# Moving the next batch's normalisation steps on the Vector engine relative to the per-group softmax shift, with their positions in the last body retuned

A Trainium2 kernel in raw Bass, reviewed for correctness before it was run.

## The reference

~~~python
import numpy as np
import jax
import jax.numpy as jnp
def _softmax(x, axis=-1):
    return jax.nn.softmax(x, axis=axis)
def _gelu(x):
    return jax.nn.gelu(x, approximate=True)
def _silu(x):
    return jax.nn.silu(x)
def _sigmoid(x):
    return jax.nn.sigmoid(x)
def _layernorm(x, axis=-1, eps=1e-5):
    m = jnp.mean(x, axis=axis, keepdims=True)
    v = jnp.var(x, axis=axis, keepdims=True)
    return (x - m) / jnp.sqrt(v + eps)
def _scatter_add(tgt, idx, src, axis=0):
    return tgt.at[idx].add(src)
def _segment_sum(src, seg, n):
    return jax.ops.segment_sum(src, seg, n)
kernel_name = 'mk_conv_preact_d1_conv_nhwc128_34a615'
def setup_inputs(seed: int = 0):
    np.random.seed(seed)
    _w = jnp.asarray
    def _rec_inputs():
        import jax
        import jax.numpy as jnp
        _gk = jax.random.key(seed)
        x = -1.904e-05 + 0.9999 * jax.random.normal(jax.random.fold_in(_gk, 1), (8, 200, 288, 128), jnp.float32)
        return x
    x = _rec_inputs()
    def _L0_conv_setup():
        import jax, jax.numpy as jnp
        import numpy as np
        B, N, L, D, K = (8, 200, 288, 128, 128)
        key = jax.random.key(seed)
        ks = jax.random.split(key, 6)
        s = 1.0 / np.sqrt(D)
        return {'X': jax.random.normal(ks[0], (B, N, L, D), dtype=jnp.float32), 'pattern': jax.random.normal(ks[1], (K, D), dtype=jnp.float32), 'Wq': jax.random.normal(ks[2], (D, D), dtype=jnp.float32) * s, 'bq': jax.random.normal(ks[3], (D,), dtype=jnp.float32) * s, 'Wk': jax.random.normal(ks[4], (D, D), dtype=jnp.float32) * s, 'bk': jax.random.normal(ks[5], (D,), dtype=jnp.float32) * s}
    _L0_conv_all = _L0_conv_setup()
    _L0_conv_in = {k: v for k, v in _L0_conv_all.items() if k in ('pattern', 'Wq', 'bq', 'Wk', 'bk', )}
    del _L0_conv_all
    return {
        "x": x,
        "L0_conv_pattern": _L0_conv_in["pattern"],
        "L0_conv_Wq": _L0_conv_in["Wq"],
        "L0_conv_bq": _L0_conv_in["bq"],
        "L0_conv_Wk": _L0_conv_in["Wk"],
        "L0_conv_bk": _L0_conv_in["bk"],
    }
def reference(x, L0_conv_pattern, L0_conv_Wq, L0_conv_bq, L0_conv_Wk, L0_conv_bk):
    import jax
    import jax.numpy as jnp
    def _L0_conv_ref(X, pattern, Wq, bq, Wk, bk):
        import jax, jax.numpy as jnp
        import numpy as np
        B, N, L, D, K = (8, 200, 288, 128, 128)
        pat_k = pattern @ Wk.T + bk
        qry = jnp.einsum('bnld,ed->bnle', X, Wq) + bq
        temperature = jnp.sqrt(jnp.asarray(D, dtype=X.dtype))
        weight = jnp.einsum('kd,bnld->bnlk', pat_k, qry) / temperature
        weight = jax.nn.softmax(weight, axis=3)
        w_X = jnp.einsum('bnlk,kd->bnld', weight, pattern)
        return w_X
    def _gn(v, G=32, eps=1e-5):
        B_, H_, W_, C_ = v.shape
        g = v.reshape(B_, H_, W_, G, C_ // G)
        m = jnp.mean(g, axis=(1, 2, 4), keepdims=True)
        s = jnp.var(g, axis=(1, 2, 4), keepdims=True)
        return ((g - m) / jnp.sqrt(s + eps)).reshape(v.shape)
    def _ln_c(v, eps=1e-6):
        m = jnp.mean(v, axis=-1, keepdims=True)
        s = jnp.var(v, axis=-1, keepdims=True)
        return (v - m) / jnp.sqrt(s + eps)
    def _ln_t(v, eps=1e-5):
        m = jnp.mean(v, axis=-1, keepdims=True)
        s = jnp.var(v, axis=-1, keepdims=True)
        return (v - m) / jnp.sqrt(s + eps)
    def _to_tokens(v):
        B_, H_, W_, C_ = v.shape
        return v.reshape(B_, H_ * W_, C_)
    def _from_tokens(t, like):
        return t.reshape(like.shape)
    x = x + _L0_conv_ref(_gn(x), L0_conv_pattern, L0_conv_Wq, L0_conv_bq, L0_conv_Wk, L0_conv_bk)
    return x
_drawn_inputs = setup_inputs
def setup_inputs(seed=0):
    import zlib
    import numpy as np
    out = dict(_drawn_inputs(seed))
    spreads = {}
    factors = {'L0_conv_bq': 4.64, 'L0_conv_bk': 8.0}
    for name, (base, spread) in spreads.items():
        noise = np.random.default_rng([zlib.crc32(name.encode()), seed]).standard_normal(out[name].shape)
        drawn = base * np.exp(spread * noise) if base else spread * noise
        out[name] = jnp.asarray(drawn.astype(out[name].dtype))
    for name, factor in factors.items():
        out[name] = (out[name] * factor).astype(out[name].dtype)
    return out
~~~

## The kernel before

This version passed the check below.

~~~python
from contextlib import ExitStack
import concourse.bass as bass
from concourse import mybir
ALU = mybir.AluOpType
ACT = mybir.ActivationFunctionType
F32 = mybir.dt.float32
AX_X = mybir.AxisListType.X
P = 128
TILES = 3
GROUP_CHUNK = 3
CHUNK_T = TILES * GROUP_CHUNK
CHUNKS = 10
BODY = GROUP_CHUNK * CHUNKS
SLAB_CHUNKS = 5
SLAB_T = CHUNK_T * SLAB_CHUNKS
SLAB_BUFS = 5
RESIDENT = 4
RES_CHUNKS = RESIDENT * SLAB_CHUNKS
RES_BODIES = RES_CHUNKS // CHUNKS
NG = 32
EPS = 1e-5
XBUFS = CHUNKS
REFILL_LAG = 9
RING = 3
BANKS = 2
LOWEST = -3.0e38
LEAD = 4
def program(nc, x, pattern, Wq, bq, Wk, bk, out):
    B, H, W_, C = x.shape
    K = pattern.shape[0]
    assert C == P and K == P
    tokens = H * W_
    batch_t = tokens // P
    batch_chunks = batch_t // CHUNK_T
    bodies = batch_chunks // CHUNKS
    slabs = batch_chunks // SLAB_CHUNKS
    assert batch_t == bodies * CHUNKS * CHUNK_T and slabs == 2 * SLAB_BUFS and RES_BODIES * CHUNKS == RES_CHUNKS
    assert tokens == P * batch_t
    all_bodies = B * bodies
    CW = C // NG
    W1 = C + 1
    inv_sqrt_d = float(C) ** -0.5
    half_count = SLAB_T * CW // 2
    means = slabs * 2
    x_chunks = x.rearrange("b h w c -> (b h w c)").rearrange("(n p f) -> n p f", p=P, f=CHUNK_T * C)
    out_chunks = out.rearrange("b h w c -> (b h w c)").rearrange("(n p f) -> n p f", p=P, f=CHUNK_T * C)
    with ExitStack() as ctx:
        def sb(name, shape, dt=F32):
            return ctx.enter_context(nc.sbuf_tensor(name, shape, dt))
        def sem(name):
            return ctx.enter_context(nc.semaphore(name))
        slab = sb("slab", [P, SLAB_BUFS, SLAB_CHUNKS, CHUNK_T * C])
        x_sb = sb("x_sb", [P, XBUFS, CHUNK_T * C])
        xT_sb = sb("xT_sb", [P, RING, TILES * P])
        shift_sb = sb("shift_sb", [P, RING, TILES * K])
        top = sb("top", [P, RING, TILES])
        prob_sb = sb("prob_sb", [P, RING, TILES * P])
        y_sb = sb("y_sb", [P, RING, TILES * C])
        rsum = sb("rsum", [P, RING, TILES])
        ident = sb("ident", [P, P])
        mean_w = sb("mean_w", [P, P])
        pat_aug = sb("pat_aug", [P, W1])
        Wq_sb = sb("Wq_sb", [P, C])
        Wk_sb = sb("Wk_sb", [P, C])
        bq_sb = sb("bq_sb", [P, 1])
        bk_sb = sb("bk_sb", [P, 1])
        WkT_sb = sb("WkT_sb", [P, P])
        patT_sb = sb("patT_sb", [P, P])
        patkT_sb = sb("patkT_sb", [P, K])
        A_sb = sb("A_sb", [P, K])
        bias_c = sb("bias_c", [P, K])
        M_sb = sb("M_sb", [P, 2, K])
        bias_sb = sb("bias_sb", [P, K])
        stats = sb("stats", [P, NG, slabs, 6])
        mean_sum = sb("mean_sum", [P, NG])
        dev = sb("dev", [P, NG, means])
        dev2 = sb("dev2", [P, NG, means])
        spread = sb("spread", [P, NG, means])
        spread_sum = sb("spread_sum", [P, NG])
        by_channel = sb("by_channel", [P, 2, NG, CW])
        neg_mean = sb("neg_mean", [P, 1])
        var_eps = sb("var_eps", [P, 1])
        minus_half = sb("minus_half", [P, 1])
        part_weight = sb("part_weight", [P, NG])
        rstd = sb("rstd", [P, 1])
        def banks(name):
            return ctx.enter_context(nc.psum_tensor(name, [P, BANKS, 512], F32))
        xT_ps = banks("xT_ps")
        logit_ps = banks("logit_ps")
        turn_ps = banks("turn_ps")
        mix_ps = banks("mix_ps")
        x_turned = sem("x_turned")
        x_cols = sem("x_cols")
        logits_ready = sem("logits_ready")
        maxed = sem("maxed")
        shifted = sem("shifted")
        logits_turned = sem("logits_turned")
        probs = sem("probs")
        mixed = sem("mixed")
        recips = sem("recips")
        scaled = sem("scaled")
        added = sem("added")
        per_group = [x_turned, x_cols, logits_ready, maxed, shifted, logits_turned,
                     probs, mixed, recips, scaled, added]
        x_loaded = [sem(f"x_loaded{i}") for i in range(XBUFS)]
        out_stored = [sem(f"out_stored{i}") for i in range(2)]
        slab_loaded = [sem(f"slab_loaded{i}") for i in range(SLAB_BUFS)]
        slab_used = sem("slab_used")
        consts_loaded = sem("consts_loaded")
        pool_const = sem("pool_const")
        vec_const = sem("vec_const")
        set_pe = sem("set_pe")
        set_dve = sem("set_dve")
        norm_pe = sem("norm_pe")
        norm_dve = sem("norm_dve")
        norm_pool = sem("norm_pool")
        block = ctx.enter_context(nc.Block())
        def done(g):
            return g + 1 + LEAD
        def work_chunk(a):
            return batch_chunks - RES_CHUNKS + a if a < RES_CHUNKS else a - RES_CHUNKS
        def x_place(a):
            if a < RES_CHUNKS:
                return slab[:, (slabs - RESIDENT + a // SLAB_CHUNKS) % SLAB_BUFS, a % SLAB_CHUNKS, :]
            return x_sb[:, a % XBUFS, :]
        def x_columns(it, k):
            cols = slice(k % GROUP_CHUNK * TILES * C, (k % GROUP_CHUNK + 1) * TILES * C)
            return x_place(first_chunk(it) + k // GROUP_CHUNK)[:, cols]
        def first_chunk(it):
            return it * CHUNKS if isinstance(it, int) and it < RES_BODIES else RES_CHUNKS
        def batch_at(b, it, k):
            return b + 1 if k >= BODY and isinstance(it, int) and it == bodies - 1 else b
        def slab_landed(b, j):
            return (b * (slabs // SLAB_BUFS) + j // SLAB_BUFS + 1) * 16 * SLAB_CHUNKS
        def steps(n, first, count, stages):
            for k in range(first, first + count):
                for f, lag in stages:
                    if k >= lag:
                        f(n, k - lag)
        def drain_steps(n, stages):
            for k in range(BODY, BODY + max(lag for _, lag in stages)):
                for f, lag in stages:
                    if k - lag < BODY:
                        f(n, k - lag)
        def all_batches(eng, fill, unrolled, stages, drain_stages=None):
            def first_bodies(b, unrolled, ahead):
                for it in range(unrolled):
                    steps(b * bodies + it, fill, BODY, stages(b, it, ahead))
                if unrolled < bodies - 1:
                    with eng.Fori(unrolled, bodies - 1) as it:
                        steps(b * bodies + it, fill, BODY, stages(b, it, ahead))
            steps(0, 0, fill, stages(0, 0, False))
            with eng.Fori(0, B - 1) as b:
                first_bodies(b, unrolled, True)
                steps(b * bodies + (bodies - 1), fill, BODY, stages(b, bodies - 1, True))
            first_bodies(B - 1, min(unrolled, RES_BODIES), False)
            last = stages(B - 1, bodies - 1, False)
            steps(all_bodies - 1, fill, BODY - fill, last)
            drain_steps(all_bodies - 1, drain_stages or last)
        def tile(ap, buf, t, width=P, step=P):
            return ap[:, buf, t * step:t * step + width]
        NORM_PE, NORM_DVE, NORM_POOL = 3, 9, 4
        MEAN_AT, MOMENTS_AT, BIAS_AT = 24, 27, BODY
        SPARE = TILES * K
        @block.sync
        def _(sp):
            for dst, src in ((Wk_sb[:, :], Wk), (pat_aug[:, 0:C], pattern), (Wq_sb[:, :], Wq),
                             (bq_sb[:, :], bq.rearrange("(p a) -> p a", a=1)),
                             (bk_sb[:, :], bk.rearrange("(p a) -> p a", a=1))):
                sp.dma_start(dst, src).then_inc(consts_loaded, 16)
            def load_piece(b, j, i):
                sp.dma_start(slab[:, j % SLAB_BUFS, i, :],
                             x_chunks[b * batch_chunks + (j * SLAB_CHUNKS + i)]).then_inc(slab_loaded[j % SLAB_BUFS], 16)
            def load_slab(b, j):
                for i in range(SLAB_CHUNKS):
                    load_piece(b, j, i)
            def load_again(b, i):
                sp.dma_start(x_sb[:, i % XBUFS, :], x_chunks[b * batch_chunks + i]).then_inc(x_loaded[i % XBUFS], 16)
            for j in range(SLAB_BUFS):
                load_slab(0, j)
            for j in range(SLAB_BUFS, slabs):
                sp.wait_ge(slab_used, j - SLAB_BUFS + 1)
                load_slab(0, j)
            for i in range(XBUFS):
                load_again(0, i)
            sp.wait_ge(slab_used, SLAB_BUFS + 1)
            load_slab(1, 0)
            with_work = {2: (1, 5), 3: (1, 6), 4: (1, 7), 5: (1, 8), 6: (1, 9), 7: (2, 0)}
            def wait_stored(b, a):
                sp.wait_ge(out_stored[a % 2], (b * (batch_chunks // 2) + (a // 2 + 1)) * 16)
            def refill(b, a, ahead):
                if a < RES_CHUNKS:
                    if ahead:
                        load_piece(b + 1, 1 + a // SLAB_CHUNKS, a % SLAB_CHUNKS)
                else:
                    nxt = a - RES_CHUNKS + XBUFS
                    if nxt < batch_chunks - RES_CHUNKS:
                        load_again(b, nxt)
                    elif ahead:
                        load_again(b + 1, nxt - (batch_chunks - RES_CHUNKS))
            def batch(b, ahead):
                for a in range(batch_chunks):
                    sp.wait_ge(added, done(b * (bodies * BODY) + (a * GROUP_CHUNK + GROUP_CHUNK - 1)))
                    sp.dma_start(out_chunks[b * batch_chunks + work_chunk(a)],
                                 x_place(a)).then_inc(out_stored[a % 2], 16)
                    step, j = with_work.get(a // SLAB_CHUNKS, (B, 0))
                    if step <= ahead:
                        if a % SLAB_CHUNKS == 0:
                            sp.wait_ge(slab_used, (b + step) * slabs + (j - SLAB_BUFS + 1))
                        load_piece(b + step, j, a % SLAB_CHUNKS)
                    if a > 0:
                        wait_stored(b, a - 1)
                        refill(b, a - 1, ahead)
                wait_stored(b, batch_chunks - 1)
                refill(b, batch_chunks - 1, ahead)
            with sp.Fori(0, B - 2) as b:
                batch(b, 2)
            batch(B - 2, 1)
            batch(B - 1, 0)
        @block.gpsimd
        def _(pool):
            for s in per_group:
                pool.sem_inc(s, LEAD)
            pool.memset(part_weight[:, :], 1.0 / half_count).then_inc(pool_const, 1)
            pool.memset(ident[:, :], 0.0).then_inc(pool_const, 1)
            pool.memset(mean_w[:, :], 1.0 / (P * means)).then_inc(pool_const, 1)
            pool.memset(minus_half[:, :], -0.5).then_inc(pool_const, 1)
            pool.wait_ge(pool_const, 4)
            pool.affine_select(out=ident[:, :], in_=ident[:, :], compare_op=ALU.not_equal, fill=1.0,
                               base=0, pattern=[[-1, P]], channel_multiplier=1).then_inc(pool_const, 1)
            def own_variances(b):
                pool.wait_ge(norm_dve, b * NORM_DVE + 1)
                own = stats[:, :, :, :].rearrange("p g s (h f) -> p g (s h) f", f=3)[:, :, :, 2]
                weight = part_weight[:, :].unsqueeze(2).broadcast_to((P, NG, means))
                pool.tensor_tensor(spread[:, :, :], own, weight, ALU.mult).then_inc(norm_pool, 1)
            def squares(b):
                pool.wait_ge(norm_dve, b * NORM_DVE + 3)
                pool.tensor_tensor(dev2[:, :, :], dev[:, :, :], dev[:, :, :], ALU.mult).then_inc(norm_pool, 1)
            def both(b):
                pool.wait_ge(norm_pool, b * NORM_POOL + 2)
                pool.tensor_tensor(spread[:, :, :], spread[:, :, :], dev2[:, :, :], ALU.add).then_inc(norm_pool, 1)
            def inverse_std(b):
                pool.wait_ge(norm_dve, b * NORM_DVE + 7)
                pool.tensor_tensor(rstd[:, :], var_eps[:, :], minus_half[:, :], ALU.pow).then_inc(norm_pool, 1)
            norm = {MEAN_AT - 4: [own_variances], MEAN_AT - 3: [squares, both], MOMENTS_AT - 4: [inverse_std]}
            def body(b, it, ahead):
                n = b * bodies + it
                for k in range(BODY):
                    for f in norm.get(k, ()) if ahead else ():
                        f(b + 1)
                    pool.wait_ge(scaled, done(n * BODY + k))
                    pool.tensor_tensor(x_columns(it, k), x_columns(it, k), y_sb[:, k % RING, :],
                                       ALU.add).then_inc(added, 1)
            def batch(b, ahead):
                for it in range(RES_BODIES):
                    body(b, it, False)
                with pool.Fori(RES_BODIES, bodies - 1) as it:
                    body(b, it, False)
                body(b, bodies - 1, ahead)
            for fs in norm.values():
                for f in fs:
                    f(0)
            with pool.Fori(0, B - 1) as b:
                batch(b, True)
            batch(B - 1, False)
        @block.scalar
        def _(act):
            def evacuate_x(n, k):
                g = n * BODY + k
                act.wait_ge(x_turned, done(g))
                act.wait_ge(logits_ready, done(g - RING))
                act.activation(xT_sb[:, k % RING, :], xT_ps[:, k % BANKS, 0:TILES * P],
                               ACT.Copy).then_inc(x_cols, 1)
            def exponential(n, k):
                g = n * BODY + k
                act.wait_ge(logits_turned, done(g))
                act.wait_ge(mixed, done(g - RING))
                act.activation(prob_sb[:, k % RING, :], turn_ps[:, k % BANKS, 0:TILES * P],
                               ACT.Exp).then_inc(probs, 1)
            def scale(n, k):
                g = n * BODY + k
                act.wait_ge(recips, done(g))
                act.wait_ge(added, done(g - RING))
                for t in range(TILES):
                    last = act.activation(tile(y_sb, k % RING, t), tile(mix_ps, k % BANKS, t, C, W1),
                                          ACT.Copy, scale=rsum[:, k % RING, t:t + 1])
                last.then_inc(scaled, 1)
            stages = [(evacuate_x, 0), (scale, 4), (exponential, 2)]
            all_batches(act, 4, 0, lambda b, it, ahead: stages)
        @block.vector
        def _(dve):
            dve.memset(pat_aug[:, C:W1], 1.0).then_inc(vec_const, 1)
            dve.wait_ge(set_pe, 1)
            dve.tensor_copy(WkT_sb[:, :], xT_ps[:, 0, 0:P]).then_inc(set_dve, 1)
            dve.tensor_copy(patT_sb[:, :], xT_ps[:, 0, P:2 * P]).then_inc(set_dve, 1)
            dve.wait_ge(set_pe, 2)
            dve.tensor_scalar(patkT_sb[:, :], logit_ps[:, 0, 0:K], bk_sb[:, 0:1], None, ALU.add).then_inc(set_dve, 1)
            dve.wait_ge(set_pe, 3)
            dve.tensor_scalar(A_sb[:, :], turn_ps[:, 0, 0:K], inv_sqrt_d, None, ALU.mult).then_inc(set_dve, 1)
            dve.tensor_scalar(bias_c[:, :], turn_ps[:, 0, K:2 * K], inv_sqrt_d, None, ALU.mult).then_inc(set_dve, 1)
            def slab_stats(buf, j, group):
                view = slab[:, buf].rearrange("p i (t g e) -> p (i t) g e", g=NG, e=CW)
                return dve.bn_stats(stats[:, group, j, :], view[:, :, group, :])
            RECIP_LAG = 3
            def normalisation(b):
                step = [0]
                def link(ins):
                    step[0] += 1
                    ins.then_inc(norm_dve, 1)
                    dve.wait_ge(norm_dve, b * NORM_DVE + step[0])
                def by_channels(i, s):
                    link(dve.tensor_copy(by_channel[:, i], s[:, :].unsqueeze(2).broadcast_to((P, NG, CW))))
                part = stats[:, :, :, :].rearrange("p g s (h f) -> p g (s h) f", f=3)
                def sum_of_means():
                    dve.wait_ge(slab_used, (b + 1) * slabs)
                    link(dve.tensor_reduce(mean_sum[:, :], part[:, :, :, 1], AX_X, ALU.add))
                    by_channels(0, mean_sum)
                def deviations():
                    dve.wait_ge(norm_pe, b * NORM_PE + 1)
                    mean = logit_ps[:, MEAN_AT % BANKS, SPARE:SPARE + NG].unsqueeze(2).broadcast_to((P, NG, means))
                    link(dve.tensor_tensor(dev[:, :, :], part[:, :, :, 1], mean, ALU.subtract))
                def sum_of_squares():
                    dve.wait_ge(norm_pool, b * NORM_POOL + 3)
                    link(dve.tensor_reduce(spread_sum[:, :], spread[:, :, :], AX_X, ALU.add))
                    by_channels(1, spread_sum)
                def moments():
                    dve.wait_ge(norm_pe, b * NORM_PE + 2)
                    got = logit_ps[:, MOMENTS_AT % BANKS, SPARE:SPARE + 2]
                    link(dve.tensor_scalar(neg_mean[:, :], got[:, 0:1], -1.0, None, ALU.mult))
                    link(dve.tensor_scalar(var_eps[:, :], got[:, 1:2], EPS, None, ALU.add))
                def scale_rows():
                    dve.wait_ge(norm_pool, (b + 1) * NORM_POOL)
                    link(dve.tensor_scalar(M_sb[:, b % 2, :], A_sb[:, :], rstd[:, 0:1], None, ALU.mult))
                def bias():
                    dve.wait_ge(norm_pe, b * NORM_PE + 3)
                    link(dve.tensor_tensor(bias_sb[:, :], logit_ps[:, BIAS_AT % BANKS, SPARE:SPARE + K],
                                           bias_c[:, :], ALU.add))
                return {MEAN_AT - 2: [sum_of_means], MEAN_AT: [deviations], MOMENTS_AT - 1: [sum_of_squares],
                        MOMENTS_AT: [moments], BIAS_AT - 1: [scale_rows], BIAS_AT: [bias]}
            def shift(n, k, between=()):
                g = n * BODY + k
                dve.wait_ge(logits_ready, done(g))
                for f in between:
                    f()
                if k >= RECIP_LAG:
                    reciprocal(n, k - RECIP_LAG)
                for t in range(TILES):
                    own = tile(logit_ps, k % BANKS, t)
                    last = dve.tensor_tensor_reduce(own, own, bias_sb[:, :], 1.0, LOWEST, ALU.add, ALU.max,
                                                    top[:, k % RING, t:t + 1])
                last.then_inc(maxed, 1)
                dve.wait_ge(maxed, done(g))
                dve.wait_ge(logits_turned, done(g - RING))
                dve.tensor_tensor(shift_sb[:, k % RING, :].rearrange("p (t k) -> p t k", t=TILES),
                                  logit_ps[:, k % BANKS, 0:TILES * K].rearrange("p (t k) -> p t k", t=TILES),
                                  top[:, k % RING, :].unsqueeze(2).broadcast_to((P, TILES, K)),
                                  ALU.subtract).then_inc(shifted, 1)
            def reciprocal(n, k):
                g = n * BODY + k
                dve.wait_ge(mixed, done(g))
                dve.wait_ge(scaled, done(g - RING))
                sums = mix_ps[:, k % BANKS, 0:TILES * W1].rearrange("p (t c) -> p t c", t=TILES)[:, :, C]
                dve.reciprocal(rsum[:, k % RING, :], sums).then_inc(recips, 1)
            stats_at = [0] + [j * GROUP_CHUNK * SLAB_CHUNKS + REFILL_LAG for j in range(1, RESIDENT)]
            even_from = RESIDENT * GROUP_CHUNK * SLAB_CHUNKS + REFILL_LAG
            stats_end = (bodies - 1) * BODY + MEAN_AT - 2 - RECIP_LAG
            stats_at += [even_from + (stats_end - even_from) * i // (slabs - RESIDENT)
                         for i in range(slabs - RESIDENT + 1)]
            def stages(b, it, ahead):
                norm = normalisation(b + 1) if ahead and it == bodies - 1 else {}
                def statistics(_, k):
                    at = it * BODY + (k - RECIP_LAG)
                    if at >= stats_end:
                        return
                    j = max(i for i in range(slabs) if stats_at[i] <= at)
                    begin, span = stats_at[j], stats_at[j + 1] - stats_at[j]
                    if at == begin:
                        dve.wait_ge(slab_loaded[j % SLAB_BUFS], slab_landed(b + 1, j))
                    for group in range((at - begin) * NG // span, (at - begin + 1) * NG // span):
                        last = slab_stats(j % SLAB_BUFS, j, group)
                        if group == NG - 1:
                            last.then_inc(slab_used, 1)
                def shift_and_norm(n, k):
                    shift(n, k, norm.get(k, ()))
                return [(shift_and_norm, 0)] + ([(statistics, 0)] if ahead else [])
            with dve.Fori(0, slabs // SLAB_BUFS) as h:
                for buf in range(SLAB_BUFS):
                    dve.wait_ge(slab_loaded[buf], 16 * SLAB_CHUNKS * (h + 1))
                    for group in range(NG):
                        last = slab_stats(buf, h * SLAB_BUFS + buf, group)
                    last.then_inc(slab_used, 1)
            for fs in normalisation(0).values():
                for f in fs:
                    f()
            all_batches(dve, RECIP_LAG, bodies - 1, stages, [(reciprocal, RECIP_LAG)])
        @block.tensor
        def _(pe):
            pe.wait_ge(consts_loaded, 16 * 5)
            pe.wait_ge(pool_const, 5)
            pe.wait_ge(vec_const, 1)
            pe.transpose(xT_ps[:, 0, 0:P], Wk_sb[:, :], ident[:, :])
            pe.transpose(xT_ps[:, 0, P:2 * P], pat_aug[:, 0:C], ident[:, :]).then_inc(set_pe, 1)
            pe.wait_ge(set_dve, 2)
            pe.matmul(logit_ps[:, 0, 0:K], WkT_sb[:, :], patT_sb[:, :], start=True, stop=True).then_inc(set_pe, 1)
            pe.wait_ge(set_dve, 3)
            pe.matmul(turn_ps[:, 0, 0:K], Wq_sb[:, :], patkT_sb[:, :], start=True, stop=True)
            pe.matmul(turn_ps[:, 0, K:2 * K], bq_sb[:, :].broadcast_to((P, P)), patkT_sb[:, :],
                      start=True, stop=True).then_inc(set_pe, 1)
            pe.wait_ge(set_dve, 5)
            def norm_product(b, k):
                if k == MEAN_AT:
                    pe.wait_ge(norm_dve, b * NORM_DVE + 1)
                    pe.matmul(logit_ps[:, k % BANKS, SPARE:SPARE + NG], mean_w[:, :], mean_sum[:, :],
                              start=True, stop=True).then_inc(norm_pe, 1)
                if k == MOMENTS_AT:
                    pe.wait_ge(norm_dve, b * NORM_DVE + 5)
                    for i in range(2):
                        last = pe.matmul(logit_ps[:, k % BANKS, SPARE + i:SPARE + i + 1],
                                         by_channel[:, i].rearrange("p g e -> p (g e)"),
                                         mean_w[:, 0:1], start=True, stop=True)
                    last.then_inc(norm_pe, 1)
                if k == BIAS_AT:
                    pe.wait_ge(norm_dve, b * NORM_DVE + 8)
                    pe.matmul(logit_ps[:, k % BANKS, SPARE:SPARE + K], neg_mean[:, :].broadcast_to((P, P)),
                              M_sb[:, b % 2, :], start=True, stop=True).then_inc(norm_pe, 1)
            def turn_x(n, k, b, it):
                if k >= BODY:
                    k_next, k = k, k - BODY
                    b, it = (b + 1, 0) if isinstance(it, int) and it == bodies - 1 else (b, it + 1)
                    g = n * BODY + k_next
                else:
                    g = n * BODY + k
                if first_chunk(it) == RES_CHUNKS and k % GROUP_CHUNK == 0:
                    pe.wait_ge(x_loaded[k // GROUP_CHUNK], (b * (bodies - RES_BODIES) + (it - (RES_BODIES - 1))) * 16)
                pe.wait_ge(x_cols, done(g - BANKS))
                x_now = x_columns(it, k)
                for t in range(TILES):
                    last = pe.transpose(tile(xT_ps, k % BANKS, t), x_now[:, t * C:(t + 1) * C], ident[:, :])
                last.then_inc(x_turned, 1)
            def logits(n, k, b, next_batch=None):
                g = n * BODY + k
                pe.wait_ge(x_cols, done(g))
                pe.wait_ge(shifted, done(g - BANKS))
                if next_batch is not None:
                    norm_product(next_batch, k)
                for t in range(TILES):
                    last = pe.matmul(tile(logit_ps, k % BANKS, t), tile(xT_sb, k % RING, t), M_sb[:, b % 2, :],
                                     start=True, stop=True)
                last.then_inc(logits_ready, 1)
            def turn_logits(n, k):
                g = n * BODY + k
                pe.wait_ge(shifted, done(g))
                pe.wait_ge(probs, done(g - BANKS))
                for t in range(TILES):
                    last = pe.transpose(tile(turn_ps, k % BANKS, t), tile(shift_sb, k % RING, t), ident[:, :])
                last.then_inc(logits_turned, 1)
            def mix(n, k):
                g = n * BODY + k
                pe.wait_ge(probs, done(g))
                pe.wait_ge(scaled, done(g - BANKS))
                for t in range(TILES):
                    last = pe.matmul(tile(mix_ps, k % BANKS, t, W1, W1), tile(prob_sb, k % RING, t), pat_aug[:, :],
                                     start=True, stop=True)
                last.then_inc(mixed, 1)
            def stages(b, it, ahead):
                carried = b + 1 if ahead and isinstance(it, int) and it == bodies - 1 else None
                return [(lambda n, k: turn_x(n, k, b, it), 0), (lambda n, k: logits(n, k, batch_at(b, it, k), carried), 1),
                        (turn_logits, 2), (mix, 3)]
            for k in (MEAN_AT, MOMENTS_AT, BIAS_AT):
                norm_product(0, k)
            pe.wait_ge(norm_dve, NORM_DVE)
            all_batches(pe, 3, RES_BODIES, stages)
_INS = ['x', 'L0_conv_pattern', 'L0_conv_Wq', 'L0_conv_bq', 'L0_conv_Wk', 'L0_conv_bk']
_OUTS = [((8, 200, 288, 128), 'float32')]
def kernel(**inputs):
    import numpy as _np
    import concourse.bacc as _bacc
    from concourse import mybir as _mybir
    from concourse.bass_utils import run_bass_kernel_spmd as _run
    nc = _bacc.Bacc("TRN2", target_bir_lowering=False, num_devices=1)
    arrays, args = {}, []
    for name in _INS:
        a = _np.ascontiguousarray(inputs[name])
        arrays[f"in_{name}_dram"] = a
        args.append(nc.dram_tensor(f"in_{name}_dram", a.shape, _mybir.dt.from_np(a.dtype), kind="ExternalInput").ap())
    for i, (shape, dtype) in enumerate(_OUTS):
        dt = _mybir.dt.from_np(_np.dtype(dtype))
        args.append(nc.dram_tensor(f"out_{i}_dram", shape, dt, kind="ExternalOutput").ap())
    program(nc, *args)
    r = _run(nc, [arrays], core_ids=[0])
    got = tuple(r.results[0][f"out_{i}_dram"] for i in range(len(_OUTS)))
    return got[0]
~~~

## The change

While one batch is processed, the kernel computes the next batch's group-norm moments and folds them into `M_sb` and `bias_sb`. The change lets the critical max-and-subtract work of each group run first and places the normalisation links after it, so that the TensorE gets `shifted` without waiting for them. Only `bias` stays ahead of the shift, because the shift of group `BIAS_AT` needs it. `MEAN_AT` and the positions of the sum of squares, the inverse deviation and the row scaling are moved so that the cross-engine chain still finishes before the next batch starts.

~~~diff
--- before.py
+++ after.py
@@ -159,9 +159,9 @@
             drain_steps(all_bodies - 1, drain_stages or last)
         def tile(ap, buf, t, width=P, step=P):
             return ap[:, buf, t * step:t * step + width]
         NORM_PE, NORM_DVE, NORM_POOL = 3, 9, 4
-        MEAN_AT, MOMENTS_AT, BIAS_AT = 24, 27, BODY
+        MEAN_AT, MOMENTS_AT, BIAS_AT = 23, 27, BODY
         SPARE = TILES * K
         @block.sync
         def _(sp):
             for dst, src in ((Wk_sb[:, :], Wk), (pat_aug[:, 0:C], pattern), (Wq_sb[:, :], Wq),
@@ -241,9 +241,9 @@
                 pool.tensor_tensor(spread[:, :, :], spread[:, :, :], dev2[:, :, :], ALU.add).then_inc(norm_pool, 1)
             def inverse_std(b):
                 pool.wait_ge(norm_dve, b * NORM_DVE + 7)
                 pool.tensor_tensor(rstd[:, :], var_eps[:, :], minus_half[:, :], ALU.pow).then_inc(norm_pool, 1)
-            norm = {MEAN_AT - 4: [own_variances], MEAN_AT - 3: [squares, both], MOMENTS_AT - 4: [inverse_std]}
+            norm = {MEAN_AT - 4: [own_variances], MEAN_AT - 3: [squares, both], MOMENTS_AT - 3: [inverse_std]}
             def body(b, it, ahead):
                 n = b * bodies + it
                 for k in range(BODY):
                     for f in norm.get(k, ()) if ahead else ():
@@ -334,15 +334,15 @@
                 def bias():
                     dve.wait_ge(norm_pe, b * NORM_PE + 3)
                     link(dve.tensor_tensor(bias_sb[:, :], logit_ps[:, BIAS_AT % BANKS, SPARE:SPARE + K],
                                            bias_c[:, :], ALU.add))
-                return {MEAN_AT - 2: [sum_of_means], MEAN_AT: [deviations], MOMENTS_AT - 1: [sum_of_squares],
-                        MOMENTS_AT: [moments], BIAS_AT - 1: [scale_rows], BIAS_AT: [bias]}
-            def shift(n, k, between=()):
+                return {MEAN_AT - 2: sum_of_means, MEAN_AT: deviations, MOMENTS_AT - 2: sum_of_squares,
+                        MOMENTS_AT: moments, MOMENTS_AT + 1: scale_rows, BIAS_AT: bias}
+            def shift(n, k, first=None):
                 g = n * BODY + k
                 dve.wait_ge(logits_ready, done(g))
-                for f in between:
-                    f()
+                if first is not None:
+                    first()
                 if k >= RECIP_LAG:
                     reciprocal(n, k - RECIP_LAG)
                 for t in range(TILES):
                     own = tile(logit_ps, k % BANKS, t)
@@ -380,19 +380,20 @@
                         last = slab_stats(j % SLAB_BUFS, j, group)
                         if group == NG - 1:
                             last.then_inc(slab_used, 1)
                 def shift_and_norm(n, k):
-                    shift(n, k, norm.get(k, ()))
+                    shift(n, k, norm.get(k) if k == BIAS_AT else None)
+                    if k in norm and k != BIAS_AT:
+                        norm[k]()
                 return [(shift_and_norm, 0)] + ([(statistics, 0)] if ahead else [])
             with dve.Fori(0, slabs // SLAB_BUFS) as h:
                 for buf in range(SLAB_BUFS):
                     dve.wait_ge(slab_loaded[buf], 16 * SLAB_CHUNKS * (h + 1))
                     for group in range(NG):
                         last = slab_stats(buf, h * SLAB_BUFS + buf, group)
                     last.then_inc(slab_used, 1)
-            for fs in normalisation(0).values():
-                for f in fs:
-                    f()
+            for f in normalisation(0).values():
+                f()
             all_batches(dve, RECIP_LAG, bodies - 1, stages, [(reciprocal, RECIP_LAG)])
         @block.tensor
         def _(pe):
             pe.wait_ge(consts_loaded, 16 * 5)
~~~

## The check

The check is the build for the chip, then a run in the instruction-level simulator with its race detector on. The run must end, and the outputs must be finite and agree with the reference within bounds. The ways it can end:

A. it passes
B. a data race: two accesses to the same memory (SBUF, PSUM or DRAM) that nothing orders, a PSUM bank conflict among them
C. a semaphore race: a wait that different increments can meet, or an increment or clear that is not ordered with a wait and can change what the wait sees
D. deadlock or hang: instructions wait on each other for ever, whether the build finds the cycle, the simulator stops, or the run times out
E. NaN or inf turns up in an output or on the way
F. wrong values: finite, but they differ from the reference by more than the check allows
G. a read of memory that was never written or still holds another tile's data, or an access out of bounds
H. the build refuses the kernel: no space, an operand or instruction that the hardware rules do not allow, or a check of the builder such as low-precision accumulation
I. the chip stops the program with an error

## The review, before the run

With these shapes `bodies`=5, `BODY`=30, `slabs`=10 and `BANKS`=2. The normalisation now runs in the last body at k=21 (`sum_of_means`), 23 (`deviations`), 25 (`sum_of_squares`), 27 (`moments`), 28 (`scale_rows`) and 30 (`bias`). The keys are distinct, and the prologue's dict order is the dependency order.

**`logit_ps` banks (least trusted).** PE writes the statistics products into the spare columns (`SPARE`=384 up) of bank `k % BANKS`, the bank that also holds group k's logits in columns 0:384. PE takes that bank again two groups later, after `pe.wait_ge(shifted, done(g - BANKS))`. In the old version the DVE read of the spare columns sat between `logits_ready` and the shift, so `shifted` also covered that read.

Now `norm[k]()` runs after `shift(...)`, whose last instruction has already done `.then_inc(shifted, 1)`.
- At k=23, `deviations` reads bank 1, columns 384:416, after `shifted`(23). `logits`(25) writes bank 1, columns 0:384, and needs only `x_cols`(25) and `shifted`(23).
- At k=27, `moments` reads bank 1, columns 384:386. `logits`(29) writes bank 1 after `shifted`(27).

Other waits do not close the gap:
- PE step 25 ends with `turn_logits`(23) and `mix`(22), which need `shifted`(23), `probs`(22) and `scaled`(20). `turn_x`(26) needs `x_cols`(24).
- ACT reaches `x_cols`(25) after `scale`(20), which needs `recips`(20) (issued inside shift(23), before `deviations`) and `added`(17).
- The first PE wait that implies `deviations` is `norm_dve` +5 at k=27, two groups too late.

The bytes are disjoint, but bank and quadrants are the same. The Trainium skill's PSUM page says two engines on one bank and quadrant collide even at disjoint columns, and that the guard must go by bank. The prologue follows this rule: `pe.wait_ge(norm_dve, NORM_DVE)` holds `logits`(0) until `bias` has finished reading bank 0.

In time, the read of 640 elements probably ends before PE gets through `turn_logits`(23), `mix`(22) and `turn_x`(26). A checker that looks only at actual overlap could therefore stay silent. A checker of ordering would not.

**`bias` at k=30.** It still runs before the shift of its group, so `shifted`(30) covers its read of bank 0. `bias_sb` is replaced after shift(29) and before shift(30), which is correct.

**Same bytes of the spare columns.** Mean and moments products now share bank 1. The k=27 product waits for `norm_dve` +5, after `deviations` (+3). Safe.

**Counts.** DVE links number 2+1+2+2+1+1=9=`NORM_DVE`. Pool makes 4 and PE makes 3. The waits for +1, +3, +5, +7 and +8 still name the same producers.

**Deadlock.**
- Pool stops before add 19 until `sum_of_means`, after shift(21).
- It stops before add 20 until `deviations`, after shift(23).
- It stops before add 24 until `moments`, after shift(27).
- Shift(27) needs ACT step 26, whose `scale`(22) needs only `added`(19); Pool has already issued 23. For shift(23) the need is `added`(15) against 19 issued.
- BULLET PE at k=30 waits for `norm_dve` +8, which shift(28) precedes. No cycle.

**Statistics.** `stats_end` becomes 138, so the last `bn_stats` falls at k=20, one step before `sum_of_means`. `stats_at` continues 69, 80, 92, 103, 115, 126, 138. Slab 9 is requested by chunk 34, after `added`(104), well before DVE wants it. Safe.

**Other buffers.**
- `M_sb` alternates by batch, and its old readers precede the awaited `logits_ready`.
- `stats`, `spread`, `dev`, `by_channel` and `mean_sum` are reused only after their readers' semaphores have been awaited.

**Numerics, shapes and build.** The arithmetic, dtypes and operands are unchanged. A `start=True` in `logits`(25) clears bits over the bank but leaves the data in columns 384 and up.

Chances: A 0.17, B 0.77, C 0.01, D 0.02, E 0.005, F 0.01, G 0.005, H 0.005, I 0.005.
Forecast: B

## The result

The version failed with a data race.

~~~text
PsumBankConflict: PSUM bank conflict (core 0): PE WRITE(logit_ps) and the earlier DVE READ(logit_ps) both use PSUM bank 3, partitions 0-31, and nothing orders them: the earlier instruction is DVE instruction #1807 and engine PE is only synchronized with DVE instructions through #1806. Two engines may not access one 2048-byte PSUM bank within the same 32-partition quadrant at the same time, reads included and whether or not their bytes overlap (here partitions 0-127 on DVE and 0-127 on PE): the bank is one single-ported RAM per partition and the hardware does not arbitrate. On trn2 the NEFF runs to completion and NRT reports TRAINIUM_NC_ERROR_TYPE_PSUM_COLLISION (NRT_EXEC_COMPLETED_WITH_ERR, code 1004), a colliding read can return corrupted data and a colliding Activation or DVE write is mostly dropped; measured for every pairing of a PE write, an Activation read or write and a DVE read or write in one block, clean across quadrants and across banks. Order the two with a semaphore wait, or put them on different banks. (neuron-cc's scheduler fences such pairs, in a pass concourse does not run; Tile serializes the accesses to each PSUM bank.)
Prior Instruction I-7423 : DVE TensorTensor wait:S[norm_pe]>=R[DVE_tmp_7420] out=[dt.float32@dev_set:[[640, 128], [1, 640]]] in=[dt.float32@stats_set+1:[[1920, 128], [3, 640]], dt.float32@logit_ps_set+896:[[1024, 128], [1, 32], [0, 20]]] op=AluOpType.subtract  update:S[norm_dve]++1
Current Instruction I-11389 :  PE Matmult wait:S[shifted]>=R[PE_tmp_11335] out=[dt.float32@logit_ps_set+512:[[1024, 128], [1, 128]]] in=[dt.float32@M_sb_set:R[PE_tmp_8920][[256, 128], [1, 128]], dt.float32@xT_sb_set+384:[[1152, 128], [1, 128]]] start_tensor_calc=True stop_tensor_calc=True tile_size=(128, 128) tile_position=(0, 0) 
~~~

## The repair

A later version passed the same check. Against the failing version:

~~~diff
--- before.py
+++ after.py
@@ -381,8 +381,9 @@
                         if group == NG - 1:
                             last.then_inc(slab_used, 1)
                 def shift_and_norm(n, k):
-                    shift(n, k, norm.get(k) if k == BIAS_AT else None)
-                    if k in norm and k != BIAS_AT:
+                    short = k in (MOMENTS_AT, BIAS_AT)
+                    shift(n, k, norm.get(k) if short else None)
+                    if k in norm and not short:
                         norm[k]()
                 return [(shift_and_norm, 0)] + ([(statistics, 0)] if ahead else [])
             with dve.Fori(0, slabs // SLAB_BUFS) as h:
@@ -413,6 +414,8 @@
                     pe.wait_ge(norm_dve, b * NORM_DVE + 1)
                     pe.matmul(logit_ps[:, k % BANKS, SPARE:SPARE + NG], mean_w[:, :], mean_sum[:, :],
                               start=True, stop=True).then_inc(norm_pe, 1)
+                if k == MEAN_AT + BANKS:
+                    pe.wait_ge(norm_dve, b * NORM_DVE + 3)
                 if k == MOMENTS_AT:
                     pe.wait_ge(norm_dve, b * NORM_DVE + 5)
                     for i in range(2):
~~~

## Which parts matter

Each of these was run through the same check:

- only the part of the repair at lines 384 to 385 (from `shift(n, k, norm.get(k) if k == BIAS_AT else None)`) of the failing version: failed with a data race, as before
- only the part of the repair at lines 416 to 416 (from `if k == MOMENTS_AT:`) of the failing version: failed with a data race, as before

## Why

**The fault.** The old `shift` ran the normalisation link between `dve.wait_ge(logits_ready, done(g))` and the subtract that ends in `.then_inc(shifted, 1)`. A PE wait on `shifted` for group k therefore also covered any DVE read of the spare columns of that group's bank.

The change calls `shift(n, k, norm.get(k) if k == BIAS_AT else None)` and only afterwards `norm[k]()`. For `deviations` and `moments`, which read `logit_ps`, the read now follows the increment that hands the bank back to PE. `sum_of_means`, `sum_of_squares` and `scale_rows` moved too, but they read no PSUM.

**The message.** The earlier instruction reads `logit_ps_set+896`. That is 512 + 384: bank 1 of `logit_ps`, column `SPARE`. It subtracts into `dev`, so it is `deviations` at k = `MEAN_AT` = 23.

The later instruction writes `logit_ps_set+512`, bank 1, from `xT_sb_set+384`, ring slot 1, and waits on `shifted`. Group 25 fits, since 25 % 2 = 1 and 25 % 3 = 1. Bank 3 of the message fits `logit_ps` lying after the two banks of `xT_ps`.

The order of events is as follows.
- DVE finishes the subtract of group 23 and increments `shifted`. It then issues `deviations` on the same bank. No `bn_stats` comes between, because `shift_and_norm` calls `norm[k]()` straight after `shift`, and `statistics` is a later stage of the step.
- PE, at `logits`(25), waits for `x_cols`(25) and for `shifted` of group 25 − 2 = 23, and then writes the bank.
- `shifted`(23) vouches for everything on DVE up to the subtract and not for the next instruction. This agrees with PE being synchronised through #1806 when the read is #1807.

The bytes are disjoint: columns 0 to 383 against 384 to 415. The rule goes by bank and quadrant, so that does not help.

`moments` has the same fault. It reads bank 1 after `shifted`(27), and `logits`(29) writes bank 1 once `shifted`(27) is in.

**The repair.** It has two parts, and each alone still failed with a data race.
- `short = k in (MOMENTS_AT, BIAS_AT)` puts `moments` back ahead of the shift, so `shifted`(27) covers its reads again. Alone it leaves `deviations` against `logits`(25).
- `if k == MEAN_AT + BANKS:` makes PE wait for `norm_dve` at `b * NORM_DVE + 3` before the matmuls of group 25. The third link is `deviations`, so its completion is awaited. Alone it leaves `moments` against `logits`(29).

Both parts are real ordering, by completion of the reading instruction. They cure the fault and do not merely hide it. The long 640-element link stays after the shift, and the short reads of `moments` go before it.

The other edits stay in the passing version: `MEAN_AT` = 23, `MOMENTS_AT - 3` on Pool, `MOMENTS_AT - 2`, `MOMENTS_AT + 1`, and single functions in place of lists. They did not cause the race; for it, `MEAN_AT` decides which bank and which groups meet.

**Not settled.** The messages of the two partial runs are not printed, so the pair each one hit is read from the code. Whether the accesses would overlap in time is not shown.

## On a chip

It can do harm: the Trainium skill's PSUM page reports that a PE write against a VectorE read in one bank and quadrant, even at disjoint columns, raises `PSUM_COLLISION` (status 1004) and can corrupt the read, which here would spoil `dev` and so the next batch's variance. That needs the two to overlap in time, and nothing shown measures whether `deviations` is still reading when PE reaches the matmuls of group 25.

## The review in hindsight

The forecast was right. The deciding step was to see that `norm[k]()` runs after the shift "whose last instruction has already done `.then_inc(shifted, 1)`", and then to name `deviations` against `logits`(25) and `moments` against `logits`(29). The tool reported the first pair. The partial runs fit the second pair, since ordering `deviations` alone still failed.

One statement is wrong: "The first PE wait that implies `deviations` is `norm_dve` +5 at k=27, two groups too late." DVE waits for each link and then goes on to group 24, so `shifted`(24) already implies that `deviations` has finished. PE waits for `shifted`(24) in `turn_logits`(24), in the same PE step as `logits`(25) and directly after it. The order is missed by one stage and not by two groups. The conclusion stands, because the write still comes first in PE's code.

The remark that a checker looking only at actual overlap could stay silent did not apply. The message objects that nothing orders the pair.

## What to carry to other kernels

When work is moved to after a semaphore increment, list every buffer that the increment hands back and ask whether the moved work still touches it. For PSUM, ask by bank and quadrant: side data parked in spare columns shares the fate of the whole bank. For each moved read, check that the engine that next writes the bank waits, before that write, for an increment that cannot come until the read has completed; here two links that read the bank had moved, and covering either one alone still failed.
